# A change to a kernel

A Trainium2 kernel in raw Bass. Each change is traced through the code before it is run; then its result is given, and at the end why.

## The inputs

From the reference program:

~~~python
kernel_name = 'mk_gnn_preln_d2_gnn_r32_9a7814'
~~~

The reference program's inputs, by name, type and shape:

~~~text
x: float32 [50000, 128]
src: int32 [25000]
dst: int32 [25000]
edge_attr_128: float32 [25000, 128]
L0_gnn_W: float32 [128, 128]
L0_gnn_b: float32 [128]
L0_gnn_eps: float32 [1]
L1_gnn_u: float32 [16, 128]
L1_gnn_W1: float32 [128, 512]
L1_gnn_b1: float32 [128]
L1_gnn_W2: float32 [128, 384]
L1_gnn_b2: float32 [128]
~~~

## The kernel

This version passes the check below. Parts that the changes do not touch are left out, as marked.

~~~python
from contextlib import ExitStack
import concourse.bass as bass
from concourse import mybir
ALU = mybir.AluOpType
ACT = mybir.ActivationFunctionType
AX = mybir.AxisListType
F32 = mybir.dt.float32
I32 = mybir.dt.int32
P = 128
ROWS = 4
BATCH = P * ROWS
PAIR = 2 * P
UNROLL = 4
BAND_BELOW = 2
BAND_ABOVE = 2
LN_EPS = 1e-5
class Plan:
    def __init__(self, count, dense0=None, edge0=None):
        self.count, self.dense0, self.edge0 = count, dense0, edge0
        ends = [b + count for b in (dense0, edge0) if b is not None]
        self.steps = max(ends)
    def has_dense(self, s):
        return self.dense0 is not None and self.dense0 <= s < self.dense0 + self.count
# ... lines 24 to 34 left out
        self.plan, self.turn, self.slot, self.known = plan, turn, slot, known
    def at(self, offset):
        s = self.slot + offset
        return Step(self.plan, self.turn + s // UNROLL, s % UNROLL, self.known + offset)
# ... lines 39 to 59 left out
def count_before(step, start, per=1):
    return (step.number - start) * per
# ... lines 62 to 83 left out
def gnn_kernel(nc, x, src, dst, edge_attr, W0, b0, eps, u, W1, b1, W2, b2, out):
    N, D = x.shape
    E = src.shape[0]
    assert D == P
    n_batch = -(-N // BATCH)
    n_pair = -(-E // PAIR)
# ... lines 90 to 94 left out
    tail_edges = E - (n_pair - 1) * PAIR
    assert P < tail_edges < PAIR
    pad_edges = n_pair * PAIR - E
    DUMPS = 4
    assert n_pair % 2 == 0
    x1_dram = nc.dram_tensor("x1_scratch", (N + DUMPS * P, D), F32, kind="Internal").ap()
    agg_dram = nc.dram_tensor("agg_scratch", (N + DUMPS * P, D), F32, kind="Internal").ap()
    dst_dram = nc.dram_tensor("dst_padded", (n_pair * PAIR,), I32, kind="Internal").ap()
    src_dram = nc.dram_tensor("src_padded", (n_pair * PAIR,), I32, kind="Internal").ap()
    with ExitStack() as ctx:
        def sb(name, shape, dt=F32):
            return ctx.enter_context(nc.sbuf_tensor(name, shape, dt))
        def sem(name):
            return ctx.enter_context(nc.semaphore(name))
        ident = sb("ident", [P, P])
        later = sb("later", [P, PAIR])
        ones_row = sb("ones_row", [1, P])
        w0_node = sb("w0_node", [P, P])
        w0_edge = sb("w0_edge", [P, P])
        w1T = sb("w1T", [P, 4, P])
        w2T = sb("w2T", [P, 3, P])
        c1_row = sb("c1_row", [1, 2, P])
        c2_fill = sb("c2_fill", [P, ROWS, P])
        eps_ln = sb("eps_ln", [P, 1])
# ... lines 119 to 121 left out
        same = sb("same", [P, n_pair, 3 * P])
        fast = sb("fast", [1, 1], I32)
        landed = sb("landed", [1, n_pair], I32)
        X = sb("X", [P, UNROLL, 8, P])
        H = sb("H", [P, 2, 8, P])
# ... lines 127 to 130 left out
        sd = sb("sd", [P, 2, 8])
# ... lines 132 to 138 left out
        node_out = sb("node_out", [P, 2, ROWS, P])
# ... lines 140 to 142 left out
        b0_row = agg_in[0:1, 0, :, :]
# ... lines 144 to 148 left out
        bank = [ctx.enter_context(nc.psum_tensor(f"bank{i}", [P, 4, P], F32)) for i in range(8)]
        w1_in, w2_in = hT, eT
        pair_i = [X[0:n_pair, 0, 0:2, :].bitcast(I32), X[0:n_pair, 0, 2:4, :].bitcast(I32)]
        pair_f = [X[0:n_pair, 1, 0:2, :], X[0:n_pair, 1, 2:4, :]]
        equal = eT[:, :, :].rearrange("p (q c) d -> p q (c d)", q=2)
        u_col = sb("u_col", [P, 1])
        u_wide = H[:, 0, 0, :]
        eps_col = sb("eps_col", [P, 1])
        brow = H[0:1, 1, 0:2, :]
        pad_dst = sb("pad_dst", [1, pad_edges], I32)
        pad_src = sb("pad_src", [1, pad_edges], I32)
        dump_i = sb("dump_i", [P, DUMPS], I32)
        dump_f = sb("dump_f", [P, DUMPS])
        base_i = sb("base_i", [P, 1], I32)
        base_f = sb("base_f", [P, 1])
        least_f = H[0:1, 1, 2, 0:n_pair]
        overlap = H[0:1, 1, 3, 0:n_pair]
        extreme = H[0:1, 1, 4:6, 0:n_pair]
        least_i = H[0:1, 1, 6, 0:n_pair].bitcast(I32)
        bound = sb("bound", [P, 4])
        ok = sb("ok", [P, 1])
        ones_col = sb("ones_col", [P, 1])
        zero_row = H[:, 0, 1, :]
        with ExitStack() as setup:
            def ssem(name):
                return ctx.enter_context(nc.semaphore(name))
            weights_in = ssem("weights_in")
            rows_in = ssem("rows_in")
            pads_ready = ssem("pads_ready")
            padded = ssem("padded")
            pairs_in = ssem("pairs_in")
            dump_zeroed = ssem("dump_zeroed")
            consts = ssem("consts")
            dve_consts = ssem("dve_consts")
            pairs_f = ssem("pairs_f")
            turned = ssem("turned")
            w_ready = ssem("w_ready")
            biased = ssem("biased")
            chain = ssem("chain")
            counted = ssem("counted")
            table_link = ssem("table_link")
            block = setup.enter_context(nc.Block())
            @block.sync
            def _(sp):
                sp.dma_start(w1_in[:, :, :], W1.rearrange("o (c k) -> o c k", c=4)).then_inc(weights_in, 16)
                sp.dma_start(w2_in[:, 0:3, :], W2.rearrange("o (c k) -> o c k", c=3)).then_inc(weights_in, 16)
                sp.dma_start(w0_edge[:, :], W0).then_inc(weights_in, 16)
                with nc.allow_non_contiguous_dma(reason="one vector, a number to a partition"):
                    sp.dma_start(u_col[:, :], u[0:1, :].rearrange("a d -> d a")).then_inc(weights_in, 16)
                sp.dma_start(eps_col[:, :], eps.rearrange("(a d) -> a d", a=1).partition_broadcast(P)).then_inc(weights_in, 16)
                for r in range(ROWS):
                    sp.dma_start(b0_row[:, r, :], b0.rearrange("(a d) -> a d", a=1)).then_inc(rows_in, 16)
                sp.dma_start(brow[:, 0, :], b1.rearrange("(a d) -> a d", a=1)).then_inc(rows_in, 16)
                sp.dma_start(brow[:, 1, :], b2.rearrange("(a d) -> a d", a=1)).then_inc(rows_in, 16)
                sp.dma_start(dst_dram[0:E], dst).then_inc(padded, 16)
                sp.dma_start(src_dram[0:E], src).then_inc(padded, 16)
                sp.wait_ge(pads_ready, 2)
                sp.dma_start(dst_dram[E:n_pair * PAIR], pad_dst[0:1, :]).then_inc(padded, 16)
                sp.dma_start(src_dram[E:n_pair * PAIR], pad_src[0:1, :]).then_inc(padded, 16)
                sp.wait_ge(padded, 64)
                for t, of in enumerate((src_dram, dst_dram)):
                    sp.dma_start(pair_i[t], of.rearrange("(q h e) -> q h e", h=2, e=P)).then_inc(pairs_in, 16)
                sp.wait_ge(dve_consts, 4)
                for h in range(DUMPS):
                    sp.dma_start(x1_dram[N + h * P:N + (h + 1) * P, :], zero_row).then_inc(dump_zeroed, 16)
                for h in range(DUMPS):
                    sp.dma_start(agg_dram[N + h * P:N + (h + 1) * P, :], zero_row).then_inc(dump_zeroed, 16)
                sp.wait_ge(dump_zeroed, 2 * DUMPS * 16)
            @block.gpsimd
            def _(pool):
                nc.gpsimd.iota(pad_dst[:, :], pattern=[[1, pad_edges]], base=N + DUMPS * P - pad_edges,
                               channel_multiplier=0).then_inc(pads_ready, 1)
                nc.gpsimd.memset(pad_src[:, :], 0).then_inc(pads_ready, 1)
                nc.gpsimd.iota(dump_i[:, :], pattern=[[P, DUMPS]], base=N, channel_multiplier=1).then_inc(consts, 1)
                nc.gpsimd.iota(base_i[:, :], pattern=[[0, 1]], base=0, channel_multiplier=BATCH).then_inc(consts, 1)
                nc.gpsimd.iota(least_i[:, 0::2], pattern=[[32, n_pair // 2]], base=-32, channel_multiplier=0)
                nc.gpsimd.iota(least_i[:, 1::2], pattern=[[32, n_pair // 2]], base=0,
                               channel_multiplier=0).then_inc(consts, 1)
                pool.wait_ge(dve_consts, 2)
                nc.gpsimd.affine_select(out=ident[:, :], in_=ident[:, :], compare_op=ALU.not_equal, fill=1.0,
                                        base=0, pattern=[[-1, P]], channel_multiplier=1).then_inc(consts, 1)
                nc.gpsimd.affine_select(out=later[:, :], in_=later[:, :], compare_op=ALU.is_gt, fill=0.0,
                                        base=0, pattern=[[1, PAIR]], channel_multiplier=-1).then_inc(consts, 1)
            @block.tensor
            def _(pe):
                pe.wait_ge(consts, 5)
                pe.wait_ge(weights_in, 80)
                for c in range(4):
                    nc.tensor.transpose(bank[0][:, c, :], w1_in[:, c, :], ident[:, :])
                for c in range(3):
                    last = nc.tensor.transpose(bank[1][:, c, :], w2_in[:, c, :], ident[:, :])
                last.then_inc(turned, 1)
                pe.wait_ge(pairs_f, 2)
                for t in range(2):
                    for h in range(2):
                        last = nc.tensor.transpose(bank[2][:, 2 * t + h, 0:n_pair], pair_f[t][:, h, :],
                                                   ident[0:n_pair, 0:n_pair])
                last.then_inc(turned, 1)
                pe.wait_ge(chain, 4)
                for m in range(2):
                    last = nc.tensor.transpose(bank[4][0:1, 1 + m, 0:n_pair], bound[0:n_pair, m:m + 1],
                                               ident[0:n_pair, 0:n_pair])
                last.then_inc(turned, 1)
                pe.wait_ge(w_ready, 3)
                pe.wait_ge(rows_in, 16 * (ROWS + 2))
                pe.wait_ge(dve_consts, 5)
                for c, wu in enumerate((w1T[:, 3, :], w2T[:, 2, :])):
                    nc.tensor.matmul(bank[3][:, c, :], u_wide, wu, start=True, stop=False)
                    last = nc.tensor.matmul(bank[3][:, c, :], ones_row[:, :], brow[:, c, :], start=False, stop=True)
                last.then_inc(biased, 1)
                pe.wait_ge(chain, 6)
                nc.tensor.matmul(bank[5][0:1, 0, 0:1], ok[0:n_pair, :], ones_col[0:n_pair, :],
                                 start=True, stop=True).then_inc(counted, 1)
            @block.vector
            def _(dve):
                nc.vector.memset(ident[:, :], 0.0).then_inc(dve_consts, 1)
                nc.vector.memset(later[:, :], 1.0).then_inc(dve_consts, 1)
                nc.vector.memset(ones_col[:, :], 1.0).then_inc(dve_consts, 1)
                nc.vector.memset(zero_row, 0.0).then_inc(dve_consts, 1)
                nc.vector.memset(ones_row[:, :], 1.0).then_inc(dve_consts, 1)
                nc.vector.memset(eps_ln[:, :], LN_EPS).then_inc(dve_consts, 1)
                dve.wait_ge(pairs_in, 32)
                for t in range(2):
                    nc.vector.tensor_copy(pair_f[t], pair_i[t]).then_inc(pairs_f, 1)
                dve.wait_ge(consts, 5)
                nc.vector.tensor_copy(dump_f[:, :], dump_i[:, :]).then_inc(chain, 1)
                nc.vector.tensor_copy(base_f[:, :], base_i[:, :]).then_inc(chain, 1)
                dve.wait_ge(pairs_f, 2)
                nc.vector.tensor_reduce(bound[0:n_pair, 0:1], pair_f[1], AX.XY, ALU.max).then_inc(chain, 1)
                nc.vector.tensor_reduce(bound[0:n_pair, 1:2], pair_f[1], AX.XY, ALU.min).then_inc(chain, 1)
                dve.wait_ge(chain, 4)
                nc.vector.tensor_scalar(bound[0:n_pair, 2:3], bound[0:n_pair, 0:1], base_f[0:n_pair, :],
                                        float((BAND_ABOVE + 1) * BATCH), ALU.subtract, ALU.is_lt).then_inc(chain, 1)
                dve.wait_ge(chain, 5)
                nc.vector.tensor_scalar(bound[0:n_pair, 3:4], bound[0:n_pair, 1:2], base_f[0:n_pair, :],
                                        float(-BAND_BELOW * BATCH), ALU.subtract, ALU.is_ge).then_inc(w_ready, 1)
                dve.wait_ge(w_ready, 1)
                nc.vector.tensor_tensor(ok[0:n_pair, :], bound[0:n_pair, 2:3], bound[0:n_pair, 3:4],
                                        ALU.mult).then_inc(chain, 1)
                dve.wait_ge(weights_in, 80)
                nc.vector.tensor_scalar(u_wide, zero_row, u_col[:, :], None, ALU.add).then_inc(w_ready, 1)
                nc.vector.tensor_scalar(eps_col[:, :], eps_col[:, :], 1.0, None, ALU.add).then_inc(chain, 1)
                dve.wait_ge(turned, 1)
                nc.vector.tensor_copy(w1T[:, :, :], bank[0][:, :, :])
                nc.vector.tensor_copy(w2T[:, :, :], bank[1][:, 0:3, :]).then_inc(w_ready, 1)
                dve.wait_ge(chain, 7)
                nc.vector.tensor_scalar(w0_node[:, :], w0_edge[:, :], eps_col[:, :], None, ALU.mult)
                dve.wait_ge(turned, 2)
                for t in range(2):
                    for h in range(2):
                        nc.vector.tensor_copy(index[:, :, 2 * t + h], bank[2][:, 2 * t + h, 0:n_pair])
                for h in range(2):
                    last = nc.vector.tensor_copy(dst_f[:, :, h], bank[2][:, 2 + h, 0:n_pair])
                last.then_inc(chain, 1)
                dve.wait_ge(chain, 8)
                for d in range(DUMPS):
                    of = (slice(None), slice(d // 2, None, 2), d % 2)
                    nc.vector.tensor_scalar(to_dump[of], dst_f[of], -1.0, dump_f[:, d:d + 1], ALU.mult, ALU.add)
                dve.wait_ge(turned, 3)
                nc.vector.tensor_copy(extreme, bank[4][0:1, 1:3, 0:n_pair]).then_inc(table_link, 1)
                nc.vector.tensor_copy(least_f, least_i).then_inc(table_link, 1)
                dve.wait_ge(table_link, 2)
                nc.vector.tensor_tensor(overlap[:, 1:], extreme[:, 1, 1:], extreme[:, 0, 0:n_pair - 1],
                                        ALU.is_le).then_inc(table_link, 1)
                dve.wait_ge(table_link, 3)
                nc.vector.scalar_tensor_tensor(out=landed[:, 1:], in0=overlap[:, 1:], scalar=32.0, in1=least_f[:, 1:],
                                               op0=ALU.mult, op1=ALU.add)
                dve.wait_ge(biased, 1)
                for r in range(2):
                    nc.vector.tensor_copy(c1_row[:, r, :], bank[3][0:1, 0, :])
                for r in range(ROWS):
                    nc.vector.tensor_copy(c2_fill[:, r, :], bank[3][:, 1, :])
                dve.wait_ge(counted, 1)
                nc.vector.tensor_scalar(fast[:, :], bank[5][0:1, 0, 0:1], float(n_pair) - 0.5, None,
                                        ALU.is_ge).then_inc(chain, 1)
                dve.wait_ge(chain, 9)
        def node_rows(table, step):
            if step.last_batch:
                rows = table[N - tail_nodes:N, :].rearrange("(p r) d -> p r d", r=tail_rows)
                return rows, tail_parts, tail_rows
            rows = table[bass.ds(step.batch * BATCH, BATCH), :].rearrange("(p r) d -> p r d", r=ROWS)
            return rows, P, ROWS
# ... lines 331 to 335 left out
        def layer_phase(name, second, fast_plan, slow_plan, fill=False):
            with ExitStack() as scope:
                def psem(what, of=None):
                    key = f"{of or layer}_{what}"
                    if key not in semaphores:
                        semaphores[key] = ctx.enter_context(nc.semaphore(key))
# ... lines 342 to 371 left out
                z_link = psem("z_link")
                node_out_ready = psem("node_out_ready")
# ... lines 374 to 378 left out
                def wait_scattered(eng, step, e0):
                    eng.wait_ge(scattered[(step.known - e0) % 2], uses_in_two(step, e0) * 32)
                def wait_all_scattered(eng):
                    for parity in range(2):
                        eng.wait_ge(scattered[parity], 32 * (n_pair // 2))
# ... lines 384 to 395 left out
                def _(sp):
                    def program(plan):
                        d0, e0 = plan.dense0, plan.edge0
                        def tick(now):
                            ahead = now.at(3)
                            if ahead.dense:
                                if now.at(-1).dense:
                                    sp.wait_ge(node_out_ready, count_before(now, d0))
                                rows, parts, r = node_rows(x1_dram if second else x, ahead)
                                sp.dma_start(X[0:parts, ahead.slot, 0:r, :], rows).then_inc(x_in[ahead.slot], 16)
                            ahead = now.at(2)
                            if ahead.edge and second:
                                if now.at(-2).edge:
                                    sp.wait_ge(edge_flipped, count_before(now.at(-1), e0))
                                if ahead.last_pair:
                                    first = (n_pair - 1) * PAIR
                                    sp.dma_start(attr[:, ahead.slot, 0, :], edge_attr[first:first + P, :])\
                                      .then_inc(side_in[ahead.slot], 16)
                                    sp.dma_start(attr[0:tail_edges - P, ahead.slot, 1, :],
                                                 edge_attr[first + P:E, :]).then_inc(side_in[ahead.slot], 16)
                                else:
                                    rows = edge_attr[bass.ds(ahead.pair * PAIR, PAIR), :]
                                    sp.dma_start(attr[:, ahead.slot, :, :], rows.rearrange("(h e) d -> e h d", h=2))\
                                      .then_inc(side_in[ahead.slot], 16)
                            if ahead.edge and not second:
                                if now.at(-2).edge:
                                    sp.wait_ge(same_ready, count_before(now.at(-1), e0))
                                row = dst_dram[bass.ds(ahead.pair * PAIR, PAIR)].rearrange("(a e) -> a e", a=1)
                                sp.dma_start(dst_row[:, ahead.slot, :], row.partition_broadcast(P))\
                                  .then_inc(side_in[ahead.slot], 16)
                            if now.dense and not second:
                                rows, parts, r = node_rows(agg_dram, now)
                                sp.dma_start(rows, c2_fill[0:parts, 0:r, :]).then_inc(filled, 16)
                            done = now.at(-1)
                            if done.dense:
                                sp.wait_ge(node_out_ready, count_before(now, d0))
                                rows, parts, r = node_rows(out if second else x1_dram, done)
                                sp.dma_start(rows, node_out[0:parts, done.slot % 2, 0:r, :])\
                                  .then_inc(stored[done.slot % 2], 16)
                            if now.dense and second:
                                if e0 is not None:
                                    last_pair = now.at(BAND_ABOVE - d0 + e0)
                                    if last_pair.edge:
                                        if last_pair.at(-1).edge:
                                            wait_scattered(sp, last_pair.at(-1), e0)
                                        wait_scattered(sp, last_pair, e0)
                                    else:
                                        wait_all_scattered(sp)
                                if now.at(-2).dense:
                                    sp.wait_ge(z_link, count_before(now.at(-1), d0))
                                rows, parts, r = node_rows(agg_dram, now)
                                sp.dma_start(agg_in[0:parts, now.slot % 2, 0:r, :], rows)\
                                  .then_inc(agg_loaded[now.slot % 2], 16)
                        run_steps(sp, plan, tick)
                        if d0 is not None:
                            for s in range(2):
                                sp.wait_ge(stored[s], 16 * len(range(s, n_batch, 2)))
                            if not second:
                                sp.wait_ge(filled, 16 * n_batch)
                    both_plans(sp, program)
                @block.gpsimd
                def _(pool):
                    def program(plan):
                        d0, e0 = plan.dense0, plan.edge0
                        if e0 is None:
                            return
                        def tick(now):
                            done = now.at(-3 if second else -2)
                            if done.edge:
                                pool.wait_ge(edge_out_ready, count_before(done.at(1), e0))
                                pool.wait_ge(placed, count_before(done.at(1), e0))
                                if done.at(-2).edge:
                                    wait_scattered(pool, done.at(-2), e0)
                                if done.at(-4).edge:
                                    pool.wait_ge(scattered[(done.known - e0 + 1) % 2],
                                                 pool.value_load(landed[0:1, bass.ds(done.pair, 1)],
                                                                 min_val=32, max_val=32 * n_pair))
                                elif done.at(-1).edge:
                                    wait_scattered(pool, done.at(-1), e0)
                                if d0 is not None and not second:
                                    reach = e0 - BAND_ABOVE
                                    whole = done.at(-reach)
                                    if whole.dense:
                                        pool.wait_ge(stored[whole.slot % 2], slot2_uses(whole, d0) * 16)
                                        pool.wait_ge(stored[1 - whole.slot % 2], slot2_uses(whole.at(-1), d0) * 16)
                                    else:
                                        for s in range(2):
                                            pool.wait_ge(stored[s], 16 * len(range(s, n_batch, 2)))
                                pool.sem_inc(pool_passed, 1)
                                for h in range(2):
                                    nc.gpsimd.indirect_dma_start(
                                        out=scatter_to[:, :],
                                        out_offset=bass.IndirectOffsetOnAxis(
                                            ap=scatter_at[:, done.slot, h:h + 1], axis=0),
                                        in_=edge_out[:, done.slot % 2, h, :], in_offset=None,
                                        compute_op=ALU.add).then_inc(scattered[(done.known - e0) % 2], 16)
                            ahead = now.at(3)
                            if ahead.edge:
                                pool.wait_ge(staged, count_before(ahead.at(1), e0))
                                if now.at(-1).edge:
                                    pool.wait_ge(h_ready, count_before(now, 0))
                                pool.sem_inc(pool_passed, 1)
                                for c in range(n_src):
                                    nc.gpsimd.indirect_dma_start(
                                        out=X[:, ahead.slot, 4 + c, :], out_offset=None,
                                        in_=gather_from[:, :],
                                        in_offset=bass.IndirectOffsetOnAxis(
                                            ap=gather_at[:, ahead.slot, c:c + 1], axis=0))\
                                        .then_inc(edge_in[ahead.slot], 16)
                        run_steps(pool, plan, tick)
                        wait_all_scattered(pool)
                    both_plans(pool, program)
# ... lines 508 to 624 left out
                def _(act):
                    def program(plan):
                        d0, e0 = plan.dense0, plan.edge0
                        def tick(now):
                            nxt, later_step = now.at(1), now.at(2)
                            w = now.slot % 2
                            def deviation():
                                lo, hi = normalised(later_step, second)
                                r = later_step.slot % 2
                                act.wait_ge(mv_ready, count_before(now.at(3), 0))
                                nc.scalar.activation(sd[:, r, lo:hi], spread[:, r, lo:hi], ACT.Sqrt,
                                                     bias=eps_ln[:, :], scale=1.0 / P).then_inc(sd_ready, 1)
                            def normalise(part, parts):
                                if not (nxt.dense or nxt.edge):
                                    return
                                lo, hi = normalised(nxt, second)
                                q = nxt.slot % 2
                                if part == 0:
                                    act.wait_ge(coef_ready, count_before(nxt.at(1), 0))
                                    if now.at(-1).dense:
                                        act.wait_ge(flipped, count_before(now, d0))
                                    if now.at(-1).edge:
                                        act.wait_ge(edge_flipped if second else summed, count_before(now, e0))
                                for t in range(lo + (hi - lo) * part // parts, lo + (hi - lo) * (part + 1) // parts):
                                    last = nc.scalar.activation(H[:, q, t, :], X[:, nxt.slot, t, :], ACT.Relu,
                                                                bias=nmr[:, q, t:t + 1], scale=rstd[:, q, t:t + 1])
                                if part == parts - 1:
                                    last.then_inc(h_ready, 1)
                            def copy_hT():
                                act.wait_ge(flipped, count_before(now.at(1), d0))
                                if now.at(-1).dense:
                                    act.wait_ge(node_made, count_before(now, d0))
                                nc.scalar.copy(hT[:, :, :], bank[w if not second else 5][:, :, :])\
                                    .then_inc(hT_ready, 1)
                            def copy_sumT(of):
                                act.wait_ge(summed, count_before(of.at(1), e0))
                                if of.at(-1).edge:
                                    act.wait_ge(projected, count_before(of, e0))
                                nc.scalar.copy(sumT[:, :, :], bank[3 if second else 2][:, 0:2, :])\
                                    .then_inc(sumT_ready, 1)
                            done = now.at(-1)
                            if not second:
                                normalise(0, 2)
                                if now.dense:
                                    copy_hT()
                                normalise(1, 2)
                                if later_step.dense or later_step.edge:
                                    deviation()
                                if now.edge:
                                    copy_sumT(now)
                                if done.edge:
                                    act.wait_ge(projected, count_before(now, e0))
                                    if now.at(-3).edge:
                                        wait_scattered(act, now.at(-2).at(-1), e0)
                                    nc.scalar.copy(edge_out[:, done.slot % 2, :, :], bank[3][:, 0:2, :])\
                                        .then_inc(edge_out_ready, 1)
                                if now.edge:
                                    act.wait_ge(same_ready, count_before(now.at(1), e0))
                                    nc.scalar.copy(same[:, bass.ds(now.pair, 1), :].rearrange("p a c -> p (a c)"),
                                                   equal[:, w, :]).then_inc(same_kept, 1)
                                return
                            normalise(0, 3)
                            if now.edge:
                                act.wait_ge(edge_flipped, count_before(now.at(1), e0))
                                if now.at(-1).edge:
                                    act.wait_ge(msg_made, count_before(now, e0))
                                nc.scalar.copy(eT[:, 0:4, :], bank[0][:, :, :])
                                nc.scalar.copy(eT[:, 4:6, :], bank[1][:, 0:2, :]).then_inc(eT_ready, 1)
                            if now.dense:
                                copy_hT()
# ... lines 695 to 700 left out
                            if now.edge:
                                act.wait_ge(msg_made, count_before(now.at(1), e0))
                                if now.at(-1).edge:
                                    act.wait_ge(summed, count_before(now, e0))
# ... lines 705 to 814 left out
_INS = ['x', 'src', 'dst', 'edge_attr_128', 'L0_gnn_W', 'L0_gnn_b', 'L0_gnn_eps', 'L1_gnn_u',
        'L1_gnn_W1', 'L1_gnn_b1', 'L1_gnn_W2', 'L1_gnn_b2']
def kernel(**inputs):
# ... lines 818 to 823 left out
    for name in _INS:
        a = _np.ascontiguousarray(inputs[name])
        arrays[f"in_{name}_dram"] = a
        args.append(nc.dram_tensor(f"in_{name}_dram", a.shape, _mybir.dt.from_np(a.dtype), kind="ExternalInput").ap())
    x = inputs['x']
    out = nc.dram_tensor("out_0_dram", x.shape, _mybir.dt.from_np(_np.dtype('float32')), kind="ExternalOutput").ap()
# ... lines 830 to 833 left out
~~~

## The check

Each version is built for the chip and then run in the instruction-level simulator with its race detector on. The run must end, and the outputs must be finite and agree with the reference within bounds. A version can fail by a data race, a semaphore race, a deadlock, NaN or inf, wrong values, a read of memory that it has not written, or a refusal by the build. The simulator fills memory that was never written with NaN and refuses most reads of bytes that still belong to an earlier tile. The race detector takes semaphore waits and drains, with what follows from them, as order. Queue order serves between TensorE's matmuls and transposes, except in the row-tile case below; on another engine it does not order a compute instruction's write after an earlier compute instruction's read, whatever the distance. It also counts as data races, when nothing orders them, two engines on one PSUM bank and 32-partition quadrant, reads included; two matmuls from different row tiles of one tiling mode into one bank and quadrant; and two Pool instructions in which different Q7 cores both read or both write the same 16 partitions, the cores being counted from each operand's start partition. A wait on an engine's compute instruction covers its earlier compute instructions. Most reads of SBUF or PSUM bytes last written under another tensor's name are refused, padding included.

## Change 1, to the kernel above

~~~diff
--- before.py
+++ after.py
@@ -99,8 +99,7 @@
     assert n_pair % 2 == 0
     x1_dram = nc.dram_tensor("x1_scratch", (N + DUMPS * P, D), F32, kind="Internal").ap()
     agg_dram = nc.dram_tensor("agg_scratch", (N + DUMPS * P, D), F32, kind="Internal").ap()
-    dst_dram = nc.dram_tensor("dst_padded", (n_pair * PAIR,), I32, kind="Internal").ap()
-    src_dram = nc.dram_tensor("src_padded", (n_pair * PAIR,), I32, kind="Internal").ap()
+    last_dst = nc.dram_tensor("last_dst", (PAIR,), I32, kind="Internal").ap()
     with ExitStack() as ctx:
         def sb(name, shape, dt=F32):
             return ctx.enter_context(nc.sbuf_tensor(name, shape, dt))
@@ -155,8 +154,6 @@
         u_wide = H[:, 0, 0, :]
         eps_col = sb("eps_col", [P, 1])
         brow = H[0:1, 1, 0:2, :]
-        pad_dst = sb("pad_dst", [1, pad_edges], I32)
-        pad_src = sb("pad_src", [1, pad_edges], I32)
         dump_i = sb("dump_i", [P, DUMPS], I32)
         dump_f = sb("dump_f", [P, DUMPS])
         base_i = sb("base_i", [P, 1], I32)
@@ -168,160 +165,177 @@
         bound = sb("bound", [P, 4])
         ok = sb("ok", [P, 1])
         ones_col = sb("ones_col", [P, 1])
-        zero_row = H[:, 0, 1, :]
+        zeros = H[:, 0, 1:1 + DUMPS, :]
+        last_quarter = (n_pair - 1) // 32 * 32
         with ExitStack() as setup:
             def ssem(name):
                 return ctx.enter_context(nc.semaphore(name))
             weights_in = ssem("weights_in")
             rows_in = ssem("rows_in")
+            b0_in = ssem("b0_in")
             pads_ready = ssem("pads_ready")
-            padded = ssem("padded")
             pairs_in = ssem("pairs_in")
+            last_kept = ssem("last_kept")
             dump_zeroed = ssem("dump_zeroed")
-            consts = ssem("consts")
+            pool_consts = ssem("pool_consts")
             dve_consts = ssem("dve_consts")
             pairs_f = ssem("pairs_f")
-            turned = ssem("turned")
+            bounded = ssem("bounded")
+            band_link = ssem("band_link")
+            marked = ssem("marked")
+            index_turned = ssem("index_turned")
+            bounds_turned = ssem("bounds_turned")
+            w_turned = ssem("w_turned")
             w_ready = ssem("w_ready")
+            u_ready = ssem("u_ready")
+            one_eps = ssem("one_eps")
             biased = ssem("biased")
-            chain = ssem("chain")
             counted = ssem("counted")
+            dst_ready = ssem("dst_ready")
             table_link = ssem("table_link")
             block = setup.enter_context(nc.Block())
             @block.sync
             def _(sp):
+                sp.wait_ge(pads_ready, 2)
+                for t, of in enumerate((src, dst)):
+                    sp.dma_start(pair_i[t][0:n_pair - 1],
+                                 of[0:(n_pair - 1) * PAIR].rearrange("(q h e) -> q h e", h=2, e=P))\
+                      .then_inc(pairs_in, 16)
+                    sp.dma_start(pair_i[t][n_pair - 1:n_pair].rearrange("q h e -> q (h e)")[:, 0:tail_edges],
+                                 of[(n_pair - 1) * PAIR:E].rearrange("(a e) -> a e", a=1)).then_inc(pairs_in, 16)
+                sp.dma_start(w2_in[:, 0:3, :], W2.rearrange("o (c k) -> o c k", c=3)).then_inc(weights_in, 16)
                 sp.dma_start(w1_in[:, :, :], W1.rearrange("o (c k) -> o c k", c=4)).then_inc(weights_in, 16)
-                sp.dma_start(w2_in[:, 0:3, :], W2.rearrange("o (c k) -> o c k", c=3)).then_inc(weights_in, 16)
                 sp.dma_start(w0_edge[:, :], W0).then_inc(weights_in, 16)
                 with nc.allow_non_contiguous_dma(reason="one vector, a number to a partition"):
                     sp.dma_start(u_col[:, :], u[0:1, :].rearrange("a d -> d a")).then_inc(weights_in, 16)
                 sp.dma_start(eps_col[:, :], eps.rearrange("(a d) -> a d", a=1).partition_broadcast(P)).then_inc(weights_in, 16)
-                for r in range(ROWS):
-                    sp.dma_start(b0_row[:, r, :], b0.rearrange("(a d) -> a d", a=1)).then_inc(rows_in, 16)
                 sp.dma_start(brow[:, 0, :], b1.rearrange("(a d) -> a d", a=1)).then_inc(rows_in, 16)
                 sp.dma_start(brow[:, 1, :], b2.rearrange("(a d) -> a d", a=1)).then_inc(rows_in, 16)
-                sp.dma_start(dst_dram[0:E], dst).then_inc(padded, 16)
-                sp.dma_start(src_dram[0:E], src).then_inc(padded, 16)
-                sp.wait_ge(pads_ready, 2)
-                sp.dma_start(dst_dram[E:n_pair * PAIR], pad_dst[0:1, :]).then_inc(padded, 16)
-                sp.dma_start(src_dram[E:n_pair * PAIR], pad_src[0:1, :]).then_inc(padded, 16)
-                sp.wait_ge(padded, 64)
-                for t, of in enumerate((src_dram, dst_dram)):
-                    sp.dma_start(pair_i[t], of.rearrange("(q h e) -> q h e", h=2, e=P)).then_inc(pairs_in, 16)
-                sp.wait_ge(dve_consts, 4)
-                for h in range(DUMPS):
-                    sp.dma_start(x1_dram[N + h * P:N + (h + 1) * P, :], zero_row).then_inc(dump_zeroed, 16)
-                for h in range(DUMPS):
-                    sp.dma_start(agg_dram[N + h * P:N + (h + 1) * P, :], zero_row).then_inc(dump_zeroed, 16)
-                sp.wait_ge(dump_zeroed, 2 * DUMPS * 16)
+                sp.wait_ge(dve_consts, 6)
+                for table in (x1_dram, agg_dram):
+                    sp.dma_start(table[N:N + DUMPS * P, :].rearrange("(p h) d -> p h d", h=DUMPS), zeros)\
+                      .then_inc(dump_zeroed, 16)
+                for r in range(ROWS):
+                    sp.dma_start(b0_row[:, r, :], b0.rearrange("(a d) -> a d", a=1)).then_inc(b0_in, 16)
+                sp.wait_ge(pairs_in, 64)
+                sp.dma_start(last_dst.rearrange("(a e) -> a e", a=1),
+                             pair_i[1][n_pair - 1:n_pair].rearrange("q h e -> q (h e)")).then_inc(last_kept, 16)
+                sp.wait_ge(dump_zeroed, 32)
+                sp.wait_ge(b0_in, 16 * ROWS)
+                sp.wait_ge(last_kept, 16)
             @block.gpsimd
             def _(pool):
-                nc.gpsimd.iota(pad_dst[:, :], pattern=[[1, pad_edges]], base=N + DUMPS * P - pad_edges,
-                               channel_multiplier=0).then_inc(pads_ready, 1)
-                nc.gpsimd.memset(pad_src[:, :], 0).then_inc(pads_ready, 1)
-                nc.gpsimd.iota(dump_i[:, :], pattern=[[P, DUMPS]], base=N, channel_multiplier=1).then_inc(consts, 1)
-                nc.gpsimd.iota(base_i[:, :], pattern=[[0, 1]], base=0, channel_multiplier=BATCH).then_inc(consts, 1)
-                nc.gpsimd.iota(least_i[:, 0::2], pattern=[[32, n_pair // 2]], base=-32, channel_multiplier=0)
-                nc.gpsimd.iota(least_i[:, 1::2], pattern=[[32, n_pair // 2]], base=0,
-                               channel_multiplier=0).then_inc(consts, 1)
+                nc.gpsimd.memset(pair_i[0][last_quarter:n_pair, 1, tail_edges - P:], 0).then_inc(pads_ready, 1)
+                nc.gpsimd.iota(pair_i[1][last_quarter:n_pair, 1, tail_edges - P:], pattern=[[1, pad_edges]],
+                               base=N + DUMPS * P - pad_edges, channel_multiplier=0).then_inc(pads_ready, 1)
+                pool.wait_ge(pads_ready, 2)
                 pool.wait_ge(dve_consts, 2)
                 nc.gpsimd.affine_select(out=ident[:, :], in_=ident[:, :], compare_op=ALU.not_equal, fill=1.0,
-                                        base=0, pattern=[[-1, P]], channel_multiplier=1).then_inc(consts, 1)
+                                        base=0, pattern=[[-1, P]], channel_multiplier=1).then_inc(pool_consts, 1)
                 nc.gpsimd.affine_select(out=later[:, :], in_=later[:, :], compare_op=ALU.is_gt, fill=0.0,
-                                        base=0, pattern=[[1, PAIR]], channel_multiplier=-1).then_inc(consts, 1)
+                                        base=0, pattern=[[1, PAIR]], channel_multiplier=-1).then_inc(pool_consts, 1)
+                nc.gpsimd.iota(dump_i[:, :], pattern=[[P, DUMPS]], base=N, channel_multiplier=1).then_inc(pool_consts, 1)
+                nc.gpsimd.iota(base_i[:, :], pattern=[[0, 1]], base=0, channel_multiplier=BATCH).then_inc(pool_consts, 1)
+                nc.gpsimd.iota(least_i[:, 0::2], pattern=[[32, n_pair // 2]], base=-32,
+                               channel_multiplier=0).then_inc(pool_consts, 1)
+                nc.gpsimd.iota(least_i[:, 1::2], pattern=[[32, n_pair // 2]], base=0,
+                               channel_multiplier=0).then_inc(pool_consts, 1)
             @block.tensor
             def _(pe):
-                pe.wait_ge(consts, 5)
-                pe.wait_ge(weights_in, 80)
-                for c in range(4):
-                    nc.tensor.transpose(bank[0][:, c, :], w1_in[:, c, :], ident[:, :])
-                for c in range(3):
-                    last = nc.tensor.transpose(bank[1][:, c, :], w2_in[:, c, :], ident[:, :])
-                last.then_inc(turned, 1)
+                pe.wait_ge(pool_consts, 1)
                 pe.wait_ge(pairs_f, 2)
                 for t in range(2):
                     for h in range(2):
                         last = nc.tensor.transpose(bank[2][:, 2 * t + h, 0:n_pair], pair_f[t][:, h, :],
                                                    ident[0:n_pair, 0:n_pair])
-                last.then_inc(turned, 1)
-                pe.wait_ge(chain, 4)
+                last.then_inc(index_turned, 1)
+                pe.wait_ge(bounded, 2)
                 for m in range(2):
                     last = nc.tensor.transpose(bank[4][0:1, 1 + m, 0:n_pair], bound[0:n_pair, m:m + 1],
                                                ident[0:n_pair, 0:n_pair])
-                last.then_inc(turned, 1)
-                pe.wait_ge(w_ready, 3)
-                pe.wait_ge(rows_in, 16 * (ROWS + 2))
-                pe.wait_ge(dve_consts, 5)
+                last.then_inc(bounds_turned, 1)
+                pe.wait_ge(marked, 1)
+                nc.tensor.matmul(bank[5][0:1, 0, 0:1], ok[0:n_pair, :], ones_col[0:n_pair, :],
+                                 start=True, stop=True).then_inc(counted, 1)
+                pe.wait_ge(weights_in, 80)
+                for c in range(3):
+                    nc.tensor.transpose(bank[1][:, c, :], w2_in[:, c, :], ident[:, :])
+                for c in range(4):
+                    last = nc.tensor.transpose(bank[0][:, c, :], w1_in[:, c, :], ident[:, :])
+                last.then_inc(w_turned, 1)
+                pe.wait_ge(w_ready, 1)
+                pe.wait_ge(u_ready, 1)
+                pe.wait_ge(rows_in, 32)
+                pe.wait_ge(dve_consts, 4)
                 for c, wu in enumerate((w1T[:, 3, :], w2T[:, 2, :])):
                     nc.tensor.matmul(bank[3][:, c, :], u_wide, wu, start=True, stop=False)
                     last = nc.tensor.matmul(bank[3][:, c, :], ones_row[:, :], brow[:, c, :], start=False, stop=True)
                 last.then_inc(biased, 1)
-                pe.wait_ge(chain, 6)
-                nc.tensor.matmul(bank[5][0:1, 0, 0:1], ok[0:n_pair, :], ones_col[0:n_pair, :],
-                                 start=True, stop=True).then_inc(counted, 1)
+            @block.scalar
+            def _(act):
+                act.wait_ge(dve_consts, 5)
+                nc.scalar.activation(sd[:, 0, 0:1], eps_ln[:, :], ACT.Sqrt)
+                act.wait_ge(w_turned, 1)
+                nc.scalar.copy(w2T[:, :, :], bank[1][:, 0:3, :])
+                nc.scalar.copy(w1T[:, :, :], bank[0][:, :, :]).then_inc(w_ready, 1)
+                act.wait_ge(biased, 1)
+                for r in range(ROWS):
+                    nc.scalar.copy(c2_fill[:, r, :], bank[3][:, 1, :])
+                for r in range(2):
+                    nc.scalar.copy(c1_row[:, r, :], bank[3][0:1, 0, :])
             @block.vector
             def _(dve):
                 nc.vector.memset(ident[:, :], 0.0).then_inc(dve_consts, 1)
                 nc.vector.memset(later[:, :], 1.0).then_inc(dve_consts, 1)
                 nc.vector.memset(ones_col[:, :], 1.0).then_inc(dve_consts, 1)
-                nc.vector.memset(zero_row, 0.0).then_inc(dve_consts, 1)
                 nc.vector.memset(ones_row[:, :], 1.0).then_inc(dve_consts, 1)
                 nc.vector.memset(eps_ln[:, :], LN_EPS).then_inc(dve_consts, 1)
-                dve.wait_ge(pairs_in, 32)
+                nc.vector.memset(zeros, 0.0).then_inc(dve_consts, 1)
+                dve.wait_ge(pairs_in, 64)
                 for t in range(2):
                     nc.vector.tensor_copy(pair_f[t], pair_i[t]).then_inc(pairs_f, 1)
-                dve.wait_ge(consts, 5)
-                nc.vector.tensor_copy(dump_f[:, :], dump_i[:, :]).then_inc(chain, 1)
-                nc.vector.tensor_copy(base_f[:, :], base_i[:, :]).then_inc(chain, 1)
                 dve.wait_ge(pairs_f, 2)
-                nc.vector.tensor_reduce(bound[0:n_pair, 0:1], pair_f[1], AX.XY, ALU.max).then_inc(chain, 1)
-                nc.vector.tensor_reduce(bound[0:n_pair, 1:2], pair_f[1], AX.XY, ALU.min).then_inc(chain, 1)
-                dve.wait_ge(chain, 4)
-                nc.vector.tensor_scalar(bound[0:n_pair, 2:3], bound[0:n_pair, 0:1], base_f[0:n_pair, :],
-                                        float((BAND_ABOVE + 1) * BATCH), ALU.subtract, ALU.is_lt).then_inc(chain, 1)
-                dve.wait_ge(chain, 5)
-                nc.vector.tensor_scalar(bound[0:n_pair, 3:4], bound[0:n_pair, 1:2], base_f[0:n_pair, :],
-                                        float(-BAND_BELOW * BATCH), ALU.subtract, ALU.is_ge).then_inc(w_ready, 1)
-                dve.wait_ge(w_ready, 1)
-                nc.vector.tensor_tensor(ok[0:n_pair, :], bound[0:n_pair, 2:3], bound[0:n_pair, 3:4],
-                                        ALU.mult).then_inc(chain, 1)
-                dve.wait_ge(weights_in, 80)
-                nc.vector.tensor_scalar(u_wide, zero_row, u_col[:, :], None, ALU.add).then_inc(w_ready, 1)
-                nc.vector.tensor_scalar(eps_col[:, :], eps_col[:, :], 1.0, None, ALU.add).then_inc(chain, 1)
-                dve.wait_ge(turned, 1)
-                nc.vector.tensor_copy(w1T[:, :, :], bank[0][:, :, :])
-                nc.vector.tensor_copy(w2T[:, :, :], bank[1][:, 0:3, :]).then_inc(w_ready, 1)
-                dve.wait_ge(chain, 7)
-                nc.vector.tensor_scalar(w0_node[:, :], w0_edge[:, :], eps_col[:, :], None, ALU.mult)
-                dve.wait_ge(turned, 2)
+                nc.vector.tensor_reduce(bound[0:n_pair, 0:1], pair_f[1], AX.XY, ALU.max).then_inc(bounded, 1)
+                nc.vector.tensor_reduce(bound[0:n_pair, 1:2], pair_f[1], AX.XY, ALU.min).then_inc(bounded, 1)
+                dve.wait_ge(index_turned, 1)
                 for t in range(2):
                     for h in range(2):
                         nc.vector.tensor_copy(index[:, :, 2 * t + h], bank[2][:, 2 * t + h, 0:n_pair])
                 for h in range(2):
                     last = nc.vector.tensor_copy(dst_f[:, :, h], bank[2][:, 2 + h, 0:n_pair])
-                last.then_inc(chain, 1)
-                dve.wait_ge(chain, 8)
+                last.then_inc(dst_ready, 1)
+                dve.wait_ge(pool_consts, 6)
+                nc.vector.tensor_copy(base_f[:, :], base_i[:, :]).then_inc(band_link, 1)
+                nc.vector.tensor_copy(dump_f[:, :], dump_i[:, :]).then_inc(table_link, 1)
+                nc.vector.tensor_copy(least_f, least_i).then_inc(table_link, 1)
+                dve.wait_ge(bounded, 2)
+                dve.wait_ge(band_link, 1)
+                nc.vector.tensor_scalar(bound[0:n_pair, 2:3], bound[0:n_pair, 0:1], base_f[0:n_pair, :],
+                                        float((BAND_ABOVE + 1) * BATCH), ALU.subtract, ALU.is_lt).then_inc(band_link, 1)
+                nc.vector.tensor_scalar(bound[0:n_pair, 3:4], bound[0:n_pair, 1:2], base_f[0:n_pair, :],
+                                        float(-BAND_BELOW * BATCH), ALU.subtract, ALU.is_ge).then_inc(band_link, 1)
+                dve.wait_ge(bounds_turned, 1)
+                nc.vector.tensor_copy(extreme, bank[4][0:1, 1:3, 0:n_pair]).then_inc(table_link, 1)
+                dve.wait_ge(band_link, 3)
+                nc.vector.tensor_tensor(ok[0:n_pair, :], bound[0:n_pair, 2:3], bound[0:n_pair, 3:4],
+                                        ALU.mult).then_inc(marked, 1)
+                dve.wait_ge(dst_ready, 1)
+                dve.wait_ge(table_link, 3)
                 for d in range(DUMPS):
                     of = (slice(None), slice(d // 2, None, 2), d % 2)
                     nc.vector.tensor_scalar(to_dump[of], dst_f[of], -1.0, dump_f[:, d:d + 1], ALU.mult, ALU.add)
-                dve.wait_ge(turned, 3)
-                nc.vector.tensor_copy(extreme, bank[4][0:1, 1:3, 0:n_pair]).then_inc(table_link, 1)
-                nc.vector.tensor_copy(least_f, least_i).then_inc(table_link, 1)
-                dve.wait_ge(table_link, 2)
                 nc.vector.tensor_tensor(overlap[:, 1:], extreme[:, 1, 1:], extreme[:, 0, 0:n_pair - 1],
                                         ALU.is_le).then_inc(table_link, 1)
-                dve.wait_ge(table_link, 3)
+                dve.wait_ge(table_link, 4)
                 nc.vector.scalar_tensor_tensor(out=landed[:, 1:], in0=overlap[:, 1:], scalar=32.0, in1=least_f[:, 1:],
                                                op0=ALU.mult, op1=ALU.add)
-                dve.wait_ge(biased, 1)
-                for r in range(2):
-                    nc.vector.tensor_copy(c1_row[:, r, :], bank[3][0:1, 0, :])
-                for r in range(ROWS):
-                    nc.vector.tensor_copy(c2_fill[:, r, :], bank[3][:, 1, :])
                 dve.wait_ge(counted, 1)
-                nc.vector.tensor_scalar(fast[:, :], bank[5][0:1, 0, 0:1], float(n_pair) - 0.5, None,
-                                        ALU.is_ge).then_inc(chain, 1)
-                dve.wait_ge(chain, 9)
+                nc.vector.tensor_scalar(fast[:, :], bank[5][0:1, 0, 0:1], float(n_pair) - 0.5, None, ALU.is_ge)
+                dve.wait_ge(weights_in, 80)
+                nc.vector.tensor_scalar(eps_col[:, :], eps_col[:, :], 1.0, None, ALU.add).then_inc(one_eps, 1)
+                nc.vector.tensor_scalar(u_wide, zeros[:, 0, :], u_col[:, :], None, ALU.add).then_inc(u_ready, 1)
+                dve.wait_ge(one_eps, 1)
+                nc.vector.tensor_scalar(w0_node[:, :], w0_edge[:, :], eps_col[:, :], None, ALU.mult)
         def node_rows(table, step):
             if step.last_batch:
                 rows = table[N - tail_nodes:N, :].rearrange("(p r) d -> p r d", r=tail_rows)
@@ -420,19 +434,16 @@
                             if ahead.edge and not second:
                                 if now.at(-2).edge:
                                     sp.wait_ge(same_ready, count_before(now.at(-1), e0))
-                                row = dst_dram[bass.ds(ahead.pair * PAIR, PAIR)].rearrange("(a e) -> a e", a=1)
+                                of = last_dst[:] if ahead.last_pair else dst[bass.ds(ahead.pair * PAIR, PAIR)]
+                                row = of.rearrange("(a e) -> a e", a=1)
                                 sp.dma_start(dst_row[:, ahead.slot, :], row.partition_broadcast(P))\
                                   .then_inc(side_in[ahead.slot], 16)
                             if now.dense and not second:
                                 rows, parts, r = node_rows(agg_dram, now)
                                 sp.dma_start(rows, c2_fill[0:parts, 0:r, :]).then_inc(filled, 16)
-                            done = now.at(-1)
-                            if done.dense:
-                                sp.wait_ge(node_out_ready, count_before(now, d0))
-                                rows, parts, r = node_rows(out if second else x1_dram, done)
-                                sp.dma_start(rows, node_out[0:parts, done.slot % 2, 0:r, :])\
-                                  .then_inc(stored[done.slot % 2], 16)
                             if now.dense and second:
+                                if now.at(-2).dense:
+                                    sp.wait_ge(z_link, count_before(now.at(-1), d0))
                                 if e0 is not None:
                                     last_pair = now.at(BAND_ABOVE - d0 + e0)
                                     if last_pair.edge:
@@ -441,11 +452,15 @@
                                         wait_scattered(sp, last_pair, e0)
                                     else:
                                         wait_all_scattered(sp)
-                                if now.at(-2).dense:
-                                    sp.wait_ge(z_link, count_before(now.at(-1), d0))
                                 rows, parts, r = node_rows(agg_dram, now)
                                 sp.dma_start(agg_in[0:parts, now.slot % 2, 0:r, :], rows)\
                                   .then_inc(agg_loaded[now.slot % 2], 16)
+                            done = now.at(-1)
+                            if done.dense:
+                                sp.wait_ge(node_out_ready, count_before(now, d0))
+                                rows, parts, r = node_rows(out if second else x1_dram, done)
+                                sp.dma_start(rows, node_out[0:parts, done.slot % 2, 0:r, :])\
+                                  .then_inc(stored[done.slot % 2], 16)
                         run_steps(sp, plan, tick)
                         if d0 is not None:
                             for s in range(2):
@@ -667,17 +682,17 @@
                                 normalise(0, 2)
                                 if now.dense:
                                     copy_hT()
-                                normalise(1, 2)
-                                if later_step.dense or later_step.edge:
-                                    deviation()
-                                if now.edge:
-                                    copy_sumT(now)
                                 if done.edge:
                                     act.wait_ge(projected, count_before(now, e0))
                                     if now.at(-3).edge:
                                         wait_scattered(act, now.at(-2).at(-1), e0)
                                     nc.scalar.copy(edge_out[:, done.slot % 2, :, :], bank[3][:, 0:2, :])\
                                         .then_inc(edge_out_ready, 1)
+                                normalise(1, 2)
+                                if later_step.dense or later_step.edge:
+                                    deviation()
+                                if now.edge:
+                                    copy_sumT(now)
                                 if now.edge:
                                     act.wait_ge(same_ready, count_before(now.at(1), e0))
                                     nc.scalar.copy(same[:, bass.ds(now.pair, 1), :].rearrange("p a c -> p (a c)"),
~~~

### Trace

1. Hunks in order.
- `dst_dram` and `src_dram` go; `last_dst` (PAIR ints) arrives.
- `pad_dst` and `pad_src` go. `zero_row` becomes `zeros = H[:, 0, 1:5, :]`, and `last_quarter` is added.
- The shared semaphores `chain`, `turned`, `consts` and part of `w_ready` split into `band_link`, the existing `table_link`, `bounded`, `marked`, `index_turned`, `bounds_turned`, `w_turned`, `pool_consts`, `one_eps`, `u_ready`, `dst_ready`, plus `b0_in` and `last_kept`.
- Setup SP, Pool, PE and DVE programs are reordered. A scalar program takes over w1T, w2T, c1_row, c2_fill and adds a dummy Sqrt into `sd`.
- Phase SP: `dst_row` loads from `dst` or `last_dst`. In the second phase the `agg_in` load moves ahead of the store of `done`.
- Phase ACT, first layer: the `edge_out` copy moves before `normalise(1, 2)`.

2. Pads. Is every byte of row n_pair-1 written? Columns `tail_edges - P:` of half 1 number 128 - (tail - 128) = 256 - tail = pad_edges. Pool writes them on partitions last_quarter to n_pair-1, under X's name. SP waits `pads_ready` 2, then DMAs rows 0..n_pair-2 in full and the last row's first tail_edges. So the rows Pool touched besides the last are overwritten after the wait, and only the last row's pads survive. The iota base is unchanged, so the values match the old ones. `last_quarter` is a multiple of 32, so the start partition is a quadrant start.

3. Do Pool's cores collide? The memset and iota count cores from last_quarter, while `ident` and the rest count from partition 0. Both pad instructions share one start, and `pool.wait_ge(pads_ready, 2)` stands before the first instruction with another start. The two `least_i` iotas share partition 0 and core 0. Nothing crosses there.

4. DMA counts. `pairs_in`: 2 tables × 2 × 16 = 64, waited 64. `weights_in`: 5 × 16 = 80, waited 80. `rows_in`: 32. `dump_zeroed`: 2 × 16 = 32. `b0_in`: 4 × 16 = 64. `last_kept`: 16. Every wait takes the full total, as the Trainium skill's DMA page demands (only the full count means the data landed). The `last_dst` DMA reads X after `pairs_in` 64 and after the pads.

5. Zeros. H[:,0,1:5] is apart from u_wide H[:,0,0] and from brow, least and overlap in H[:,1]. The table view `(p h) d -> p h d` is [128,4,128], equal to `zeros`. The DVE order is ident 1, later 2, ones_col 3, ones_row 4, eps_ln 5, zeros 6. SP waits 6, PE 4 (ones_row), ACT 5 (eps_ln), Pool 2 (ident, later). Each number names the right memset.

6. PE. `pool_consts` 1 is met by the `ident` select, Pool's first increment of it, and that is the only Pool constant PE reads. `pairs_f` 2 covers pair_f. bank[2] is signalled by `index_turned` before DVE copies it. bank[4] waits `bounded` 2 and DVE waits `bounds_turned`. bank[5] waits `marked`, and DVE waits `counted`. ones_col precedes `marked` on DVE, so that wait covers it. bank[1] then bank[0] end in `w_turned`, and only ACT reads them. bank[3] waits `w_ready` 1, on ACT's w1T copy, which covers the earlier w2T copy, then `u_ready`, `rows_in` 32 and dve 4. ACT reads bank[3] after `biased`. DVE no longer touches banks 0, 1 or 3, so ACT and DVE share no bank here, and the waits above order PE with each of them.

The second `start=True` in bank[3] clears the bits over the bank, but group c=0 has closed by then, so no partial sum is lost.

7. DVE chains. The skill's Vector page says a same-engine read after write needs a semaphore, so each link is traced. base_f gives band_link 1, waited 1. The bound columns 2 and 3 give 2 and 3, waited 3 before `ok`. dump_f, least_f and extreme give table_link 1, 2, 3, waited 3 before to_dump and overlap. overlap gives 4, waited before landed. dst_f gives dst_ready. eps_col gives one_eps, waited before w0_node. zeros read for u_wide: later DVE increments such as `pairs_f` 2 were waited, covering the memset. PE reads bound columns 0 and 1 while DVE writes columns 2 and 3, which are different bytes.

8. ACT setup. `activation(sd[:, 0, 0:1], eps_ln[:, :], ACT.Sqrt)` reads after dve 5, and nobody reads its result in the block. c2_fill [P,128] copies and the c1_row partition-0 copies have legal PSUM sources.

9. Block end. The old DVE program ended with `wait_ge(chain, 9)`; the new DVE and ACT programs end on unsignalled writes (w0_node, c1_row, c2_fill). Are they ordered with the next block? The printed phases also end without compute waits: first-layer ACT finishes a tick on the `same` copy with no trailing wait, and only the DMA users wait at the end (`stored`, `filled`, `wait_all_scattered`). That fits a block exit that drains engines but not SP's DMAs. The new SP keeps waits for all its setup DMAs: `dump_zeroed`, `b0_in`, `last_kept` at the end, the others through PE and DVE. The exit's own code is not printed, so this stays a residual risk.

10. `dst_row`. For a full pair `dst[ds(pair*PAIR, PAIR)]` ends at most at (n_pair-1)*PAIR < E. The last pair takes `last_dst`, complete by step 4. `last_pair` is already used at the same offset `at(2)` for `edge_attr`, also only E rows long. How run_steps peels the last pair is left out.

11. SP second phase. Could loading first deadlock? The load at tick now waits z_link through now-2 and older scatters. node_out for now-2 was stored in tick now-1, so DVE is not held by the postponed store of now-1. agg_in's reuse keeps its own wait, `z_link, count_before(now.at(-1), d0)`, for the slot's user now-2.

12. ACT first phase. The `edge_out` copy needs `projected` through done. The old `copy_sumT(now)` made the same wait, so projection of done never needed sumT of now; it needs sumT(done), copied a tick earlier. Could it need h_ready of nxt? That belongs to the next step's flip or sums; PE's order is left out. The scatter wait is for now-3, issued in Pool tick now-1, which needs edge_out_ready for now-3 (ACT tick now-2). Pool's gathers up to that tick wait h_ready only through now-2, already given. No cycle shows. edge_out's old reader is covered by the same scattered wait, and bank[3] is read earlier than before, which only shortens its use. Pool's X reuse rests on `h_ready`, not on `edge_out_ready`.

13. Weighing. No printed line yields a fault. The riskiest accesses are the unsignalled tail writes at the setup block's end and the moved `edge_out` wait. The first is supported by the phases' own endings, the second by copy_sumT's identical `projected` wait. The forecast is a pass, with left-out PE order and block exit as the remaining doubt.

Verdict before the run: it passes the check (chance of passing: 77 in 100).

### Result

The version passed the check.

## Why change 1 passed

A near version failed with a data race:

~~~text
RaceCondition: Serialization hazard (Pool instruction with Q7 core 0 writing SBUF partitions 96-111 then Pool instruction with Q7 core 6 writing SBUF partitions 96-111): the earlier instruction is Pool instruction #7 and engine Pool is only synchronized with Pool instructions through #4 when the current instruction issues; two Q7 cores both reading, or both writing, the same 16 SBUF partitions at the same time can corrupt data and hang the Pool engine (seen on trn2 hardware). Make the Pool engine wait for the earlier instruction's completion before it issues the current one.
Earlier instruction:
[cut]
~~~

From that version to this one (the hunks that bear on the fault; 4 others are left out):

~~~diff
--- before.py
+++ after.py
@@ -228,4 +229,5 @@
                 nc.gpsimd.iota(pair_i[1][last_quarter:n_pair, 1, tail_edges - P:], pattern=[[1, pad_edges]],
                                base=N + DUMPS * P - pad_edges, channel_multiplier=0).then_inc(pads_ready, 1)
+                pool.wait_ge(pads_ready, 2)
                 pool.wait_ge(dve_consts, 2)
                 nc.gpsimd.affine_select(out=ident[:, :], in_=ident[:, :], compare_op=ALU.not_equal, fill=1.0,
~~~

The change puts the index pads straight into `pair_i` with two Pool instructions that start at `last_quarter`. The check counts the Q7 cores from each operand's start partition, so with a start of 96 core 0 writes partitions 96-111. The `affine_select` on `ident[:, :]` starts at partition 0, and there core 6 writes the same 96-111.

The line that keeps them apart is `pool.wait_ge(pads_ready, 2)`. The memset and the iota each add 1, so the count of 2 needs both pad writes finished before `ident` is issued. The two pad writes share one start, and everything after the wait starts at partition 0, so no other pair changes cores.

The near version lacked this wait and kept only `pool.wait_ge(dve_consts, 2)`, which orders Pool after Vector and says nothing about Pool's own writes. Its message names core 0 and then core 6 on 96-111, with Pool known complete only through #4 when #7 was the earlier instruction. The pair is likely a pad write, with `last_quarter` at 96, and `ident`; the operands are cut. The rule comes from the check and the message. The GPSIMD page of the Trainium skill adds that consecutive Pool instructions are no barrier between cores.

On a chip. No chip run of this version is shown, and a pass in the simulator leaves that open.

The trace in hindsight. The forecast was right. Step 3 decided it: it quoted `pool.wait_ge(pads_ready, 2)` and the differing start partitions, though for the pads and `ident` it worked out no partitions or cores. The final weighing passed over this place and named the tail writes and the moved `edge_out` wait as riskiest. The pass settles, for the simulator and the paths that this run took, the doubt of step 9 over the unsignalled writes at the block's end and that of step 12 over a cycle through `projected`. Step 9 inferred the block exit from partly printed phases; steps 10 and 12 leaned on left-out stepping and TensorE order.

To carry over. When a change makes Pool write a tile from a nonzero start partition, work out which Q7 core serves each 16 partitions for it and for the next Pool instructions with another start, and look for a Pool wait on the earlier completion between them.
